# Reloading the transposed V rows in pieces from the sync queue during the embedding and QKV phase, instead of from the scalar queue after the barrier

A Trainium2 kernel in raw Bass, reviewed for correctness before it was run.

## The reference

~~~python
import numpy as np
import jax
import jax.numpy as jnp
def _softmax(x, axis=-1):
    return jax.nn.softmax(x, axis=axis)
def _gelu(x):
    return jax.nn.gelu(x, approximate=True)
def _silu(x):
    return jax.nn.silu(x)
def _sigmoid(x):
    return jax.nn.sigmoid(x)
def _layernorm(x, axis=-1, eps=1e-05):
    m = jnp.mean(x, axis=axis, keepdims=True)
    v = jnp.var(x, axis=axis, keepdims=True)
    return (x - m) / jnp.sqrt(v + eps)
def _scatter_add(tgt, idx, src, axis=0):
    return tgt.at[idx].add(src)
def _segment_sum(src, seg, n):
    return jax.ops.segment_sum(src, seg, n)
kernel_name = 'mk_early_fusion_embed_d1_tok_img768_r4_cdc8c9'
def setup_inputs(seed: int=0):
    np.random.seed(seed)
    _w = jnp.asarray
    def _rec_inputs():
        import jax
        import jax.numpy as jnp
        _rk = jax.random.key(seed)
        x = -0.000348323 + 0.999952 * jax.random.normal(jax.random.fold_in(_rk, 1), (64, 3, 96, 96), jnp.float32)
        x_txt = jax.random.randint(jax.random.fold_in(_rk, 51), (64, 32), 0, 12564, jnp.int32)
        return (x, x_txt)
    x, x_txt = _rec_inputs()
    def _L0_tok_setup():
        import jax, jax.numpy as jnp
        import numpy as np
        PATCH = 16
        EMBED = 192
        IMG = 96
        CH = 3
        NP_ = (IMG // PATCH) ** 2
        key = jax.random.key(seed)
        k1, k2, k3 = jax.random.split(key, 3)
        x = jax.random.normal(k1, (32, CH, IMG, IMG), dtype=jnp.float32)
        in_feat = PATCH * PATCH * CH
        lim = 1.0 / np.sqrt(in_feat)
        W = jax.random.uniform(k2, (EMBED, in_feat), dtype=jnp.float32, minval=-lim, maxval=lim)
        b = jax.random.uniform(k3, (EMBED,), dtype=jnp.float32, minval=-lim, maxval=lim)
        pos = jnp.zeros((1, NP_, EMBED), dtype=jnp.float32)
        return {'x': x, 'W': W, 'b': b, 'pos': pos}
    _L0_tok_all = _L0_tok_setup()
    _L0_tok_in = {k: v for k, v in _L0_tok_all.items() if k in ('W', 'b', 'pos')}
    del _L0_tok_all
    def _L0_txt_setup():
        import jax, jax.numpy as jnp
        import numpy as np
        VOCAB = 50257
        FRONT = 768
        EMBED = 192
        key = jax.random.key(seed)
        k1, k2, k3, k4, k5, k6 = jax.random.split(key, 6)
        idxs = jax.random.randint(k1, (4, 1024), 0, VOCAB, dtype=jnp.int64 if jax.config.jax_enable_x64 else jnp.int32)
        tok_embed = jax.random.normal(k2, (VOCAB, FRONT), dtype=jnp.float32)
        lim1 = 1.0 / np.sqrt(FRONT)
        W1 = jax.random.uniform(k3, (EMBED, FRONT), minval=-lim1, maxval=lim1, dtype=jnp.float32)
        b1 = jax.random.uniform(k4, (EMBED,), minval=-lim1, maxval=lim1, dtype=jnp.float32)
        lim2 = 1.0 / np.sqrt(EMBED)
        W2 = jax.random.uniform(k5, (EMBED, EMBED), minval=-lim2, maxval=lim2, dtype=jnp.float32)
        b2 = jax.random.uniform(k6, (EMBED,), minval=-lim2, maxval=lim2, dtype=jnp.float32)
        return {'idxs': idxs, 'tok_embed': tok_embed, 'W1': W1, 'b1': b1, 'W2': W2, 'b2': b2}
    _L0_txt_all = _L0_txt_setup()
    _L0_txt_in = {k: v for k, v in _L0_txt_all.items() if k in ('tok_embed', 'W1', 'b1', 'W2', 'b2')}
    del _L0_txt_all
    def _L0_attn_setup():
        import jax, jax.numpy as jnp
        import numpy as np
        NUM_HEADS = 12
        BITS_W = 8
        BITS_A = 8
        BITS_S = 4
        EPS = 1.1920928955078125e-07
        def fq_weight(w):
            qmin, qmax = (-2 ** (BITS_W - 1), 2 ** (BITS_W - 1) - 1)
            mn = jnp.minimum(w.min(axis=1, keepdims=True), 0.0)
            mx = jnp.maximum(w.max(axis=1, keepdims=True), 0.0)
            scale = jnp.maximum((mx - mn) / float(qmax - qmin), EPS)
            zp = qmin - jnp.round(mn / scale)
            wq = jnp.clip(jnp.round(w / scale) + zp, qmin, qmax)
            return (wq - zp) * scale
        def fq_act(x):
            qmin, qmax = (-2 ** (BITS_A - 1), 2 ** (BITS_A - 1) - 1)
            mn = jnp.minimum(x.min(), 0.0)
            mx = jnp.maximum(x.max(), 0.0)
            scale = jnp.maximum((mx - mn) / float(qmax - qmin), EPS)
            zp = qmin - jnp.round(mn / scale)
            xq = jnp.clip(jnp.round(x / scale) + zp, qmin, qmax)
            return ((xq - zp) * scale, scale)
        def int_log_softmax(x, scale):
            x_int = x / scale
            x_int = x_int - x_int.max(axis=-1, keepdims=True)
            x0, n = (-0.6931, 30)
            x0_int = jnp.floor(x0 / scale)
            x_int = jnp.maximum(x_int, n * x0_int)
            q = jnp.floor(x_int / x0_int)
            r = x_int - x0_int * q
            c0 = 0.35815147
            b_int = jnp.floor(0.96963238 / c0 / scale)
            c_int = jnp.floor(1.0 / c0 / (scale * scale))
            z = r * (r + b_int) + c_int
            exp_int = jnp.clip(jnp.floor(z * jnp.exp2(n - q)), 0.0, None)
            exp_sum = exp_int.sum(axis=-1, keepdims=True)
            sm = jnp.round(exp_sum / exp_int)
            big = jnp.floor(jnp.log2(sm))
            big = jnp.where(sm - jnp.exp2(big) >= jnp.exp2(big - 1.0), big + 1.0, big)
            mask = big >= float(2 ** BITS_S)
            qlog = jnp.clip(big, 0.0, float(2 ** BITS_S - 1))
            return jnp.where(mask, 0.0, jnp.exp2(-qlog))
        key = jax.random.key(seed)
        ks = jax.random.split(key, 5)
        B, N, C = (16, 577, 192)
        return {'x': jax.random.normal(ks[0], (B, N, C), jnp.float32), 'w_qkv': jax.random.normal(ks[1], (3 * C, C), jnp.float32) * 0.02, 'b_qkv': jax.random.normal(ks[2], (3 * C,), jnp.float32) * 0.02, 'w_proj': jax.random.normal(ks[3], (C, C), jnp.float32) * 0.02, 'b_proj': jax.random.normal(ks[4], (C,), jnp.float32) * 0.02}
    _L0_attn_all = _L0_attn_setup()
    _L0_attn_in = {k: v for k, v in _L0_attn_all.items() if k in ('w_qkv', 'b_qkv', 'w_proj', 'b_proj')}
    del _L0_attn_all
    def _L0_ffn_setup():
        import jax, jax.numpy as jnp
        import numpy as np
        B, T, C = (4, 512, 192)
        E, K = (8, 2)
        def _mlp(x, wfc, wproj):
            h = jnp.square(jax.nn.relu(x @ wfc))
            return h @ wproj
        key = jax.random.key(seed)
        ks = jax.random.split(key, 6)
        s = 0.02
        return {'x': jax.random.normal(ks[0], (B, T, C), jnp.float32), 'w_fc_sh': jax.random.normal(ks[1], (C, C), jnp.float32) * s, 'w_proj_sh': jax.random.normal(ks[2], (C, C), jnp.float32) * s, 'w1': jax.random.normal(ks[3], (E, C, C), jnp.float32) * s, 'w2': jax.random.normal(ks[4], (E, C, C), jnp.float32) * s, 'router_w': jax.random.normal(ks[5], (E, C), jnp.float32) * s, 'balance_bias': jnp.zeros((E,), jnp.float32)}
    _L0_ffn_all = _L0_ffn_setup()
    _L0_ffn_in = {k: v for k, v in _L0_ffn_all.items() if k in ('w_fc_sh', 'w_proj_sh', 'w1', 'w2', 'router_w', 'balance_bias')}
    del _L0_ffn_all
    return {'x': x, 'x_txt': x_txt, 'L0_tok_W': _L0_tok_in['W'], 'L0_tok_b': _L0_tok_in['b'], 'L0_tok_pos': _L0_tok_in['pos'], 'L0_txt_tok_embed': _L0_txt_in['tok_embed'], 'L0_txt_W1': _L0_txt_in['W1'], 'L0_txt_b1': _L0_txt_in['b1'], 'L0_txt_W2': _L0_txt_in['W2'], 'L0_txt_b2': _L0_txt_in['b2'], 'L0_attn_w_qkv': _L0_attn_in['w_qkv'], 'L0_attn_b_qkv': _L0_attn_in['b_qkv'], 'L0_attn_w_proj': _L0_attn_in['w_proj'], 'L0_attn_b_proj': _L0_attn_in['b_proj'], 'L0_ffn_w_fc_sh': _L0_ffn_in['w_fc_sh'], 'L0_ffn_w_proj_sh': _L0_ffn_in['w_proj_sh'], 'L0_ffn_w1': _L0_ffn_in['w1'], 'L0_ffn_w2': _L0_ffn_in['w2'], 'L0_ffn_router_w': _L0_ffn_in['router_w'], 'L0_ffn_balance_bias': _L0_ffn_in['balance_bias']}
def reference(x, x_txt, L0_tok_W, L0_tok_b, L0_tok_pos, L0_txt_tok_embed, L0_txt_W1, L0_txt_b1, L0_txt_W2, L0_txt_b2, L0_attn_w_qkv, L0_attn_b_qkv, L0_attn_w_proj, L0_attn_b_proj, L0_ffn_w_fc_sh, L0_ffn_w_proj_sh, L0_ffn_w1, L0_ffn_w2, L0_ffn_router_w, L0_ffn_balance_bias):
    import jax
    import jax.numpy as jnp
    def _L0_tok_ref(x, W, b, pos):
        import jax, jax.numpy as jnp
        import numpy as np
        PATCH = 16
        EMBED = 192
        IMG = 96
        CH = 3
        NP_ = (IMG // PATCH) ** 2
        B, C, H, Wd = x.shape
        hp, wp = (H // PATCH, Wd // PATCH)
        patches = x.reshape(B, C, hp, PATCH, wp, PATCH)
        patches = patches.transpose(0, 2, 4, 1, 3, 5).reshape(B, hp * wp, C * PATCH * PATCH)
        out = jnp.einsum('bnf,ef->bne', patches, W) + b + pos
        return out
    def _L0_txt_ref(idxs, tok_embed, W1, b1, W2, b2):
        import jax, jax.numpy as jnp
        import numpy as np
        VOCAB = 50257
        FRONT = 768
        EMBED = 192
        x = tok_embed[idxs]
        x = jnp.einsum('bsf,ef->bse', x, W1) + b1
        x = jax.nn.gelu(x, approximate=False)
        x = jnp.einsum('bse,oe->bso', x, W2) + b2
        return x
    def _L0_attn_ref(x, w_qkv, b_qkv, w_proj, b_proj):
        import jax, jax.numpy as jnp
        import numpy as np
        NUM_HEADS = 12
        BITS_W = 8
        BITS_A = 8
        BITS_S = 4
        EPS = 1.1920928955078125e-07
        def fq_weight(w):
            qmin, qmax = (-2 ** (BITS_W - 1), 2 ** (BITS_W - 1) - 1)
            mn = jnp.minimum(w.min(axis=1, keepdims=True), 0.0)
            mx = jnp.maximum(w.max(axis=1, keepdims=True), 0.0)
            scale = jnp.maximum((mx - mn) / float(qmax - qmin), EPS)
            zp = qmin - jnp.round(mn / scale)
            wq = jnp.clip(jnp.round(w / scale) + zp, qmin, qmax)
            return (wq - zp) * scale
        def fq_act(x):
            qmin, qmax = (-2 ** (BITS_A - 1), 2 ** (BITS_A - 1) - 1)
            mn = jnp.minimum(x.min(), 0.0)
            mx = jnp.maximum(x.max(), 0.0)
            scale = jnp.maximum((mx - mn) / float(qmax - qmin), EPS)
            zp = qmin - jnp.round(mn / scale)
            xq = jnp.clip(jnp.round(x / scale) + zp, qmin, qmax)
            return ((xq - zp) * scale, scale)
        def int_log_softmax(x, scale):
            x_int = x / scale
            x_int = x_int - x_int.max(axis=-1, keepdims=True)
            x0, n = (-0.6931, 30)
            x0_int = jnp.floor(x0 / scale)
            x_int = jnp.maximum(x_int, n * x0_int)
            q = jnp.floor(x_int / x0_int)
            r = x_int - x0_int * q
            c0 = 0.35815147
            b_int = jnp.floor(0.96963238 / c0 / scale)
            c_int = jnp.floor(1.0 / c0 / (scale * scale))
            z = r * (r + b_int) + c_int
            exp_int = jnp.clip(jnp.floor(z * jnp.exp2(n - q)), 0.0, None)
            exp_sum = exp_int.sum(axis=-1, keepdims=True)
            sm = jnp.round(exp_sum / exp_int)
            big = jnp.floor(jnp.log2(sm))
            big = jnp.where(sm - jnp.exp2(big) >= jnp.exp2(big - 1.0), big + 1.0, big)
            mask = big >= float(2 ** BITS_S)
            qlog = jnp.clip(big, 0.0, float(2 ** BITS_S - 1))
            return jnp.where(mask, 0.0, jnp.exp2(-qlog))
        B, N, C = x.shape
        H = NUM_HEADS
        hd = C // H
        attn_scale = hd ** (-0.5)
        y = x @ fq_weight(w_qkv).T + b_qkv
        y, _ = fq_act(y)
        qkv = y.reshape(B, N, 3, H, hd).transpose(2, 0, 3, 1, 4)
        q, k, v = (qkv[0], qkv[1], qkv[2])
        attn = jnp.einsum('bhnd,bhmd->bhnm', q, k) * attn_scale
        attn, s_attn = fq_act(attn)
        attn = int_log_softmax(attn, s_attn)
        o = jnp.einsum('bhnm,bhmd->bhnd', attn, v)
        o = o.transpose(0, 2, 1, 3).reshape(B, N, C)
        o, _ = fq_act(o)
        o = o @ fq_weight(w_proj).T + b_proj
        o, _ = fq_act(o)
        return o
    def _L0_ffn_ref(x, w_fc_sh, w_proj_sh, w1, w2, router_w, balance_bias):
        import jax, jax.numpy as jnp
        import numpy as np
        B, T, C = (4, 512, 192)
        E, K = (8, 2)
        def _mlp(x, wfc, wproj):
            h = jnp.square(jax.nn.relu(x @ wfc))
            return h @ wproj
        Bx, Tx, Cx = x.shape
        shared = _mlp(x, w_fc_sh, w_proj_sh)
        xf = x.reshape(-1, Cx)
        logits = xf.astype(jnp.float32) @ router_w.T
        scores = jax.nn.sigmoid(logits)
        _, idx = jax.lax.top_k(scores + balance_bias, K)
        tw = jnp.take_along_axis(scores, idx, axis=-1)
        tw = tw / (tw.sum(-1, keepdims=True) + 1e-20)
        combine = (jax.nn.one_hot(idx, E, dtype=tw.dtype) * tw[..., None]).sum(1)
        h = jnp.square(jax.nn.relu(jnp.einsum('nc,ech->neh', xf, w1)))
        y = jnp.einsum('neh,ehc->nec', h, w2)
        routed = jnp.einsum('nec,ne->nc', y, combine)
        return shared + routed.reshape(Bx, Tx, Cx)
    h = _L0_tok_ref(x, L0_tok_W, L0_tok_b, L0_tok_pos)
    h = jnp.concatenate([h, _L0_txt_ref(x_txt, L0_txt_tok_embed, L0_txt_W1, L0_txt_b1, L0_txt_W2, L0_txt_b2)], axis=1)
    h = h + _L0_attn_ref(_layernorm(h, axis=-1), L0_attn_w_qkv, L0_attn_b_qkv, L0_attn_w_proj, L0_attn_b_proj)
    h = h + _L0_ffn_ref(_layernorm(h, axis=-1), L0_ffn_w_fc_sh, L0_ffn_w_proj_sh, L0_ffn_w1, L0_ffn_w2, L0_ffn_router_w, L0_ffn_balance_bias)
    return h
_drawn_inputs = setup_inputs
def setup_inputs(seed=0):
    import zlib
    import numpy as np
    out = dict(_drawn_inputs(seed))
    spreads = {'L0_tok_pos': (0.0, 0.1), 'L0_ffn_balance_bias': (0.0, 0.1)}
    factors = {'L0_txt_b1': 4.728, 'L0_attn_b_qkv': 4.367}
    for name, (base, spread) in spreads.items():
        noise = np.random.default_rng([zlib.crc32(name.encode()), seed]).standard_normal(out[name].shape)
        drawn = base * np.exp(spread * noise) if base else spread * noise
        out[name] = jnp.asarray(drawn.astype(out[name].dtype))
    for name, factor in factors.items():
        out[name] = (out[name] * factor).astype(out[name].dtype)
    return out
~~~

## The kernel before

This version passed the check below.

Parts that the change does not touch are left out, as marked.

~~~python
import math
from contextlib import ExitStack
import concourse.bass as bass
from concourse import mybir
F32 = mybir.dt.float32
F16 = mybir.dt.float16
BF16 = mybir.dt.bfloat16
I16 = mybir.dt.int16
U16 = mybir.dt.uint16
I32 = mybir.dt.int32
ALU = mybir.AluOpType
ACT = mybir.ActivationFunctionType
X = mybir.AxisListType.X
XY = mybir.AxisListType.XY
RMAX = bass.bass_isa.ReduceOp.max
P = 128
B = 64
C = 192
C1 = C - P
GRID = 6
PATCH = 16
NI = GRID * GRID
NT = 32
N = NI + NT
T = B * N
TT = T // P
H = 12
HD = C // H
MW = 6356
PAIRS = H // 2
NQ = 64
NL = N - NQ
FRONT = 768
KC = FRONT // P
SLOTS = 2 * PAIRS + 1
LEFT = 10
P_UNIT = 2.0 ** -111
F_UNIT = 2.0 ** 112 * (4.0 / 3.0) * (1.0 - 2.0 ** -9) * (1.0 + 2.0 ** -18)
QKW = 3 * NQ + N
E = 8
U = (E + 1) * C
UC = (U + P - 1) // P
TOP = 2
W2N = (E + 1) * 2 * C
WB = 2 * 2 * P + 2 * C
TILE = 256
ROUTED = TOP * T // TILE + E - 1
CAP = T + TILE
XROWS = E * CAP + (E - 1) * TILE
XW = 2 * C
WINDOWS = [(0, 5), (5, 12), (12, 17)]
SHARED_FIRST = 10
PAIRN = TT // 2
X_UNIT = 1024.0
H_UNIT = 2.0 ** -25
EPS_LN = 1e-5
EPS_Q = 1.1920928955078125e-07
MAGIC = 12582912.0
LN_EXP_SET = "natural_log_exp_and_others"
# ... lines 60 to 77 left out
def program(nc, x, x_txt, tok_W, tok_b, tok_pos, embed, W1, b1, W2, b2, w_qkv, b_qkv, w_proj, b_proj,
            w_fc_sh, w_proj_sh, w1, w2, router_w, balance_bias, ident_c, headmask_c, select_c, lower_c, out):
    ctx = ExitStack()
    with ctx:
        def sb(name, shape, dt=F32):
            return ctx.enter_context(nc.sbuf_tensor(name, shape, dt))
        sems = {}
        def sem(name):
            if name not in sems:
                sems[name] = ctx.enter_context(nc.semaphore(name))
# ... lines 88 to 103 left out
        h_dram = nc.dram_tensor("h_rows", [T, C], F32, kind="Internal").ap()
        v_dram = nc.dram_tensor("v_rows", [N, B, C], F32, kind="Internal").ap()
        w_dram = nc.dram_tensor("w_split", [P, 2 * (E + 1) * WB], F16, kind="Internal").ap()
        xg = nc.dram_tensor("x_by_expert", [XROWS, XW], F16, kind="Internal").ap()
        yg = nc.dram_tensor("y_by_tile", [ROUTED * TILE, C], F32, kind="Internal").ap()
# ... lines 109 to 111 left out
        M = sb("M", [P, MW])
        ps = ctx.enter_context(nc.psum_tensor("ps", [P, 8, 512], F32))
        used = [0]
        def misc(words, dt=F32, rows=P):
# ... lines 116 to 118 left out
            v = M[0:rows, a:a + words]
            return v if dt == F32 else v.bitcast(dt)
        ident = sb("ident", [P, P])
        ident_b = sb("ident_b", [P, P], BF16)
# ... lines 123 to 144 left out
        WROWS = [([(0, P, 0)], 0), ([(C, P, 0)], P), ([(P, C1, 0), (C + P, C1, C1)], 2 * P),
                 ([(2 * C, 96, 0)], 2 * C), ([(2 * C + 96, 96, 0)], 2 * C + 96),
                 ([(3 * C, 96, 0)], 0), ([(3 * C + 96, 96, 0)], 96)]
        WJ = [(parts[-1][1] + parts[-1][2], at) for parts, at in WROWS]
# ... lines 149 to 151 left out
        wpb1 = misc(C // 2, BF16)
        wscale = misc(8)
        vrow = misc(C)
        prow = misc(C)
        bprow = misc(C)
        bvrow = misc(C)
        yqk = R0[:, 0:3 * T].rearrange("p (k t) -> p k t", k=3)
        yv = R1[0:N, :].rearrange("p (b c) -> p b c", b=B)
        vst = R1[:, 10624:10624 + 2 * 3 * C].rearrange("p (a i c) -> p a i c", a=2, i=3)
        xT = R2[:, 0:3 * T // 2].bitcast(F16).rearrange("p (k t) -> p k t", k=3)
        XR1 = 6
        xf1 = R0[:, 14592:14592 + XR1 * C].rearrange("p (a c) -> p a c", a=XR1)
        x16 = R0[:, 15744:15744 + XR1 * C].bitcast(F16).rearrange("p (a c) -> p a c", a=XR1)
        NX = 16 + 4 * GRID
        mv = R0[:, 16896:16896 + 2 * NX].rearrange("p (i s) -> p i s", s=2)
        rs = R0[:, 16976:16976 + 3 * NX].rearrange("p (k i) -> p k i", k=3)
        bst = R0[:, 17096:17096 + 6 * NX].rearrange("p (i s) -> p i s", s=6)
        ext = R2[:, 15744:15744 + 2 * 56].rearrange("p (m k) -> p m k", m=2)
        bv_row = R2[0:3, 16144:16144 + C]
        bv_high = R2[0:3, 16336:16336 + C // 2].bitcast(BF16)
        bv_three = R2[0:3, 16432:16432 + C // 2].bitcast(BF16)
        ones_three = R2[0:3, 16528:16528 + P // 2].bitcast(BF16)
        bv_mask = R2[0:3, 16592:16594]
        STEPS = 29
        XSTEP = [k // 2 for k in range(16)] + [6 * q + 8 + w // 3 for q in range(3) for w in range(6)] + [23, 23, 23, 25, 25, 25]
        UNITS_AT = {2: 0, 3: 1, 4: 2, 5: 3, 6: 4, 7: 5, 10: 8, 11: 9, 16: 10, 17: 11, 22: 12, 23: 13, 24: 6, 25: 14, 26: 7, 27: 15}
        UNIT_ORDER = [UNITS_AT[k] for k in sorted(UNITS_AT)]
        LN_TILES = [(0, 16), (16, 22), (22, 28), (28, 34), (34, 37), (37, 40)]
        LN_STEP = [-1, 6, 12, 18, 21, 24]
        WSTEP = [9, 12, 13, 18, 19, 21]
        def x_rows(x):
            return P if x < 16 else 96
        def x_batch(x):
            return [x < b for _, b in LN_TILES].index(True)
        def x_cols(x):
            a = P * x if x < 16 else 16 * P + 96 * (x - 16)
            return slice(a, a + x_rows(x))
        def unit_tiles(u):
            return range(2 * u, 2 * u + 2) if u < 8 else range(16 + 3 * (u - 8), 19 + 3 * (u - 8))
        def unit_cols(u):
            t = unit_tiles(u)
            return slice(x_cols(t[0]).start, x_cols(t[-1]).stop)
        def v_items(u):
            return [t[k:k + 2] for t in (unit_tiles(u),) for k in range(0, len(t), 2)]
        def v_done(e):
            return sum(len(v_items(UNIT_ORDER[k])) for k in range(e))
        def v_stores(e):
            return 16 * sum(2 if UNIT_ORDER[k] < 8 else 3 for k in range(e % 2, e, 2))
        def item(e, i):
            return 3 * e + v_done(e) + i
        def item_bank(e, i):
            return 5 + item(e, i) % 3
        def item_before(e, i):
            k = item(e, i) - 3
            o = [item(n, 0) <= k for n in range(16)].count(True) - 1
# ... lines 207 to 210 left out
        VQ = R0[0:N, 0:B * C // 2].bitcast(BF16).rearrange("p (b c) -> p b c", b=B)
        QTW = 2 * NQ + NL + N
        qt = R0[:, 3 * T:3 * T + 4 * 8 * QTW // 2].bitcast(F16).rearrange("p (a k b w) -> p a k b w", a=2, k=2, b=8)
        vt = R0[0:N, B * C // 2:B * C].bitcast(F16).rearrange("p (b c) -> p b c", b=B)
        CW = SLOTS * N
# ... lines 216 to 221 left out
        rmq = misc(32 * (SLOTS + 1) // 2, F16).rearrange("p (g s) -> p g s", g=32)
        hstage = M[0:96, mb:mb + 2 * 1152].rearrange("p (a w c) -> p a w c", a=2, w=GRID)
        posb = M[0:96, mb + 2304:mb + 2304 + GRID * C].rearrange("p (w c) -> p w c", w=GRID)
        assert mb + 3456 <= used[0]
        oT = [R1[:, 0:T], R1[0:C1, T:2 * T]]
        w0 = [B * C // 2]
        def r0(words, dt=F32):
# ... lines 229 to 231 left out
            v = R0[:, a:a + words]
            return v if dt == F32 else v.bitcast(dt)
        w1_ = [2 * T]
        def r1(words, dt=F32):
# ... lines 236 to 238 left out
            v = R1[:, a:a + words]
            return v if dt == F32 else v.bitcast(dt)
        def slots(v):
            return v.rearrange("p (s k) -> p s k", k=N)
        Dq = [slots(r0(CW // 2 + N // 2, F16)) for _ in range(2)]
        Qq = [r0(CW // 2, F16) for _ in range(2)]
        PW = r0(CW // 2, I16)
        wv = [slots(r0(CW)) for _ in range(2)]
        L = [slots(r0(CW)) for _ in range(2)]
# ... lines 248 to 250 left out
        PT = [r1(SLOTS * P // 2, BF16)[0:N].rearrange("p (s q) -> p s q", s=SLOTS) for _ in range(2)]
        ident_h = r1(P // 2, F16)
        minus_a = r1(P // 2, F16)
        S = misc(3 * 2 * SLOTS).rearrange("p (a k s) -> p a k s", a=2, k=3)
# ... lines 255 to 264 left out
        PARTS = [(0, 4, 0), (2, 3, 8)]
# ... lines 266 to 268 left out
        HALVES = [range(0, 7), range(7, SLOTS)]
        pPT = ps[0:N, 4, 0:7 * P // 2].bitcast(BF16).rearrange("p (s q) -> p s q", s=7)
        rem = ps[:, 6:8, :].rearrange("p a c -> p (a c)")[:, 0:CW]
        REM = [slice(0, 512), slice(512, CW)]
# ... lines 273 to 275 left out
        WS = (E + 1) * WB
        hf = R2[:, WS:WS + TT * C].rearrange("p (i c) -> p i c", i=TT)
        w2_ = [WS + TT * C]
        def r2(words, dt=F32):
# ... lines 280 to 282 left out
            v = R2[:, a:a + words]
            return v if dt == F32 else v.bitcast(dt)
        o16 = [R1[:, 8704 + 512 * k:8704 + 512 * (k + 1)].bitcast(F16).rearrange("p (h t) -> p h t", h=2) for k in range(2)]
        q16 = r2(3 * C, F16).rearrange("p (a i c) -> p a i c", a=3, i=2)
# ... lines 287 to 291 left out
        XS = R0[:, T + TT * C:T + TT * C + 3 * T // 2].bitcast(F16).rearrange("p (k t) -> p k t", k=3)
        ZT = R0[:, 0:XW].bitcast(F16).rearrange("p (a c) -> p a c", a=2)
# ... lines 294 to 310 left out
        WN = 1152
# ... lines 312 to 315 left out
        WCH = [w1a[:, WN * k:WN * (k + 1)] for k in range(3)] + [w2f[:, WN * k:WN * (k + 1)] for k in range(3)]
        WCH_DMAS = [4, 8, 4, 2, 2, 2]
        wsplit = R2[:, 0:WS].bitcast(F16)
        ws = [R2[:, WS // 2 * k:WS // 2 * (k + 1)].bitcast(F16) for k in range(2)]
        NQE = 3 * E
# ... lines 321 to 355 left out
        EMBED_TURNS = len(turns)
        for j, (m, at) in enumerate(WJ):
            d0, d1, end = (wqT0, wqT1, 2 * P) if j < 5 else (wpb0, wpb1, C)
            turn([(wq_rows[0:m, j, 0:P], m, 0)], P, m, d0[:, at:at + m])
            turn([(wq_rows[0:m, j, P:end], m, 0)], end - P, m, d1[0:end - P, at:at + m])
        for j, row in ((3, vrow), (4, vrow), (5, prow), (6, prow)):
            turn([(None, j, 0)], P, 96, row[:, (1 - j % 2) * 96:(2 - j % 2) * 96])
        wready = []
        OPARTS = [(0, 14, 0, True), (0, 14, 0, False), (14, 26, 0, True), (14, 26, 0, False),
                  (0, 14, 1, True), (0, 14, 1, False), (14, 28, 1, True), (14, 28, 1, False),
                  (26, 32, 0, True), (26, 32, 0, False), (28, 32, 1, True), (28, 32, 1, False)]
        OCH = [slice(t, min(t + 512, T)) for t in range(0, T, 512)]
        WBLK = [slice(2 * a, 2 * b) for a, b in WINDOWS]
        SEQ = [("s", i) for i in range(SHARED_FIRST)] + [("r", t) for t in range(ROUTED)] + [("s", i) for i in range(SHARED_FIRST, PAIRN)]
        UNITS = len(SEQ)
        LAG = 3
        READY = [(TOP * P * w.stop + E * (TILE - 1)) // TILE for w in WBLK[:-1]] + [ROUTED]
        def window_of(i):
            return [i < b for _, b in WINDOWS].index(True)
        def shared_up_to(u):
            return sum(kind == "s" for kind, _ in SEQ[:u])
        def routed_up_to(u):
            return sum(kind == "r" for kind, _ in SEQ[:u])
        COMBINE_AT = []
        for i in range(PAIRN):
            free = SHARED_FIRST + READY[window_of(i)] + LAG + 5
            COMBINE_AT.append(max(free, COMBINE_AT[-1] + 1.5 if i else 0))
        COMBINE_AT = [math.ceil(at) for at in COMBINE_AT]
        STEPS = max(UNITS + LAG + 1, COMBINE_AT[-1] + 3)
# ... lines 385 to 389 left out
        QKPARTS = [(yqk[:, 0].rearrange("p (b n) -> p b n", n=N), yqk[:, 1].rearrange("p (b n) -> p b n", n=N),
# ... lines 391 to 396 left out
        def _(sp):
# ... lines 398 to 403 left out
            for j, (parts, _) in enumerate(WROWS):
                for o, m, p0 in parts:
                    src = w_qkv[o:o + m, :] if o < 3 * C else w_proj[o - 3 * C:o - 3 * C + m, :]
                    sp.dma_start(wq_rows[p0:p0 + m, j, 0:C], src).then_inc(sem("wq_rows"), 16)
                    sp.dma_start(wq_rows[p0:p0 + m, j, C:2 * P], src[:, P:C]).then_inc(sem("wq_rows"), 16)
# ... lines 409 to 411 left out
            for b in range(16):
                sp.dma_start(posb[GRID * b:GRID * (b + 1), :, :],
                             tok_pos.rearrange("o (h w) c -> (o h) w c", w=GRID)).then_inc(sem("bias_rows"), 16)
            xv = x.rearrange("b c (h r) w -> c b h (r w)", h=GRID)
            def load_images(q):
                for c in range(3):
# ... lines 418 to 444 left out
            def store_split(k):
                sp.wait_ge(sem("w_low"), k + 1)
                for hl_ in range(2):
                    to = w_dram[:, hl_ * 2 * WS // 2:(hl_ + 1) * 2 * WS // 2].rearrange("p (e x) -> p e x", x=WB)
                    if k < 3:
                        src = wst[:, k % 2, hl_, :].rearrange("p (e c) -> p e c", c=C)
                        for a in range(2):
                            lo, hi = max(6 * k, (E + 1) * a), min(6 * k + 6, (E + 1) * (a + 1))
                            if lo < hi:
                                e, s_ = slice(lo - (E + 1) * a, hi - (E + 1) * a), slice(lo - 6 * k, hi - 6 * k)
                                sp.dma_start(to[:, e, 2 * P * a:2 * P * a + C], src[:, s_, :]).then_inc(sem(f"w_stored{k % 2}"), 16)
                                sp.dma_start(to[:, e, 2 * P * a + C:2 * P * (a + 1)], src[:, s_, P:C]).then_inc(sem(f"w_stored{k % 2}"), 16)
                    else:
                        sp.dma_start(to[:, 3 * (k - 3):3 * (k - 2), 4 * P:WB],
                                     wst[:, k % 2, hl_, :].rearrange("p (e c) -> p e c", c=2 * C)).then_inc(sem(f"w_stored{k % 2}"), 16)
            def store_image(q):
                sp.wait_ge(sem("h_added"), 16 + GRID * (q + 1))
                sp.dma_start(hv[16 * q:16 * q + 16, 0:NI, :].rearrange("b (h w) c -> b h (w c)", w=GRID),
                             hstage[:, q % 2].rearrange("p w c -> p (w c)")).then_inc(sem(f"h_stored{q % 2}"), 16)
            def store_v(e):
                u = UNIT_ORDER[e]
                sp.wait_ge(sem("v_scaled"), v_done(e + 1))
                if u < 8:
                    for k, t in enumerate(unit_tiles(u)):
                        sp.dma_start(v_dram[NI:N, 4 * t:4 * t + 4, :].rearrange("n b c -> b n c"), vst[:, e % 2, k, :]).then_inc(sem(f"v_saved{e % 2}"), 16)
                else:
                    q, half = divmod(u - 8, 2)
                    for w in range(3):
                        sp.dma_start(v_dram[0:NI, 16 * q:16 * q + 16, :].rearrange("(h w) b c -> b h w c", w=GRID)[:, :, 3 * half + w, :],
                                     vst[0:96, e % 2, w, :]).then_inc(sem(f"v_saved{e % 2}"), 16)
            for s in range(STEPS + 1):
                if s in (5, 11):
                    sp.wait_ge(sem("by_patch"), s + 1)
                    load_images(2 + s // 6)
                if s - 2 in WSTEP:
                    store_split(WSTEP.index(s - 2))
                if s in (7, 13, 19, 25):
                    store_image(s // 6 - 1)
                if s - 1 in UNITS_AT:
                    store_v(UNIT_ORDER.index(UNITS_AT[s - 1]))
            sp.wait_ge(sem("t_stored"), 16 * 16)
            for a in range(2):
                sp.wait_ge(sem(f"h_stored{a}"), 32)
                sp.wait_ge(sem(f"v_saved{a}"), v_stores(16 + a))
                sp.wait_ge(sem(f"w_stored{a}"), 16 * sum(WCH_DMAS[a::2]))
            barrier(sp, "sp")
            def load_seqs(par, b, n):
                sp.dma_start(st0[:, par, 0:n], QK0[:, b, :]).then_inc(sem(f"st_qk{par}"), 16)
                sp.dma_start(st1[:, par, 0:n, 0:3 * NQ], QK1[0:C1, b, 0:3 * NQ]).then_inc(sem(f"st_qk{par}"), 16)
                sp.dma_start(st1[:, par, 0:n, 3 * NQ:QKW], QK1[C1:P, b, 3 * NQ:QKW]).then_inc(sem(f"st_qk{par}"), 16)
            def load_four(g, par, half):
                if par == 0:
                    sp.wait_ge(sem("qk_whole"), half + 1)
                    sp.wait_ge(sem("qk_chunk"), half + 1)
                else:
                    wait(sp, "scored", (g - 1) * 2)
                load_seqs(par, bass.ds(g * 4, 4), 4)
            def load_two(g, par, half):
                wait(sp, "scored", 32 + g - 1)
                load_seqs(par, bass.ds(g * 2, 2), 2)
            pipeline(sp, [(load_four, 0)], 16)
            barrier(sp, "sp")
            def spread_v(g, par, half):
                wait(sp, "o_summed", g - 1)
                for b in range(2):
                    for a in range(2):
                        sp.dma_start(stv[:, par, b, a].rearrange("p (j h d) -> p j h d", h=2, d=HD)[:, :, a, :],
                                     VQ[:, bass.ds(g * 2 + b, 1), :].rearrange("p o (j h d) -> p (o j) h d", h=2, d=HD)[:, :, a, :]).then_inc(sem(f"v_spread{par}"), 16)
            def load_rest(g, par, half):
                if not (isinstance(g, int) and g == 31):
                    return
                for k in range(2):
# ... lines 517 to 557 left out
        def _(pool):
# ... lines 559 to 571 left out
            def by_patch(n):
                q, wp = divmod(n, GRID)
                pool.wait_ge(sem(f"ximg{q % 2}"), 48 * (q // 2 + 1))
                if n >= 3:
                    pool.wait_ge(sem("pat_psum"), 16 + n - 2)
                pool.tensor_copy(xp[n % 3].rearrange("p c (r v) -> p c r v", v=PATCH),
                                 ximg[:, q % 2].rearrange("p c (r w v) -> p c r w v", w=GRID, v=PATCH)[:, :, :, wp, :]).then_inc(sem("by_patch"), 1)
            by_patch(0)
            by_patch(1)
            for s in range(STEPS):
                if s + 2 < 4 * GRID:
                    by_patch(s + 2)
            reduce_pair(Q_MX, "q_minmax")
# ... lines 585 to 611 left out
            pool.memset(ZT, 0.0).then_inc(sem("zeros"), 1)
            for w, (first, end) in enumerate(WINDOWS):
                pool.wait_ge(sem("slots"), w + 1)
                for n in range(2 * first, 2 * end):
                    for k in range(TOP):
                        pool.indirect_dma_start(xg, bass.IndirectOffsetOnAxis(ap=slot[:, n, k:k + 1], axis=0), rows2[:, n, :], None).then_inc(sem("scattered"), 16)
            pool.wait_ge(sem("y_slots"), 1)
            for i in range(PAIRN):
                ready = READY[window_of(i)]
                for a in range(4):
                    pool.wait_ge(sem(f"yr{a}"), 16 * len(range(a, ready, 4)))
                wait(pool, "combined", i - 3)
                for j in range(2):
# ... lines 625 to 628 left out
        def _(act):
# ... lines 630 to 644 left out
            def gelu(t, par, half):
                act.wait_ge(sem("z_psum"), t + 1)
                wait(act, "h_out", t - 1)
                for m in range(2):
                    last = act.activation(zT[:, par, m, :], ps[0:96, 6 + par, m * P:(m + 1) * P], ACT.Gelu, bias=biases[0:96, m:m + 1])
# ... lines 650 to 652 left out
            def turned_patches(n):
                act.wait_ge(sem("pat_psum"), 16 + n + 1)
                act.wait_ge(sem("h_out"), 16 + n - 1)
                copy(patT[:, n % 2, 0:576].rearrange("p (a f) -> p a f", a=2), ps[:, 0:2, 0:288]).then_inc(sem("patT_a"), 1)
            def split_high(k):
                raw = WCH[k]
                act.wait_ge(sem("w_unit"), 1)
                wait(act, f"w_stored{k % 2}", 16 * sum(WCH_DMAS[k % 2:k:2]))
                chain(act, "scalar_step", ident_(raw, raw, scale=s1(W_S1 if k < 3 else W_S2)))
                copy(wst[:, k % 2, 0, :], raw).then_inc(sem("w_high"), 1)
            def roots(k):
# ... lines 664 to 666 left out
            def normal(x):
                n = x_rows(x)
                h = tstage[x] if x < 16 else hstage[:, (x - 16) // GRID % 2, (x - 16) % GRID, :]
                act.wait_ge(sem("ln_done"), x_batch(x) + 1)
                wait(act, "x_low", x - XR1 + 1)
# ... lines 672 to 682 left out
            def evac_qk(e):
                u = UNIT_ORDER[e]
                for j in range(3):
                    act.wait_ge(sem("qk_psum"), e * 3 + j + 1)
                    y = yqk[:, j, :].rearrange("p (b n) -> p b n", n=N)
                    o = ps[:, item_bank(e, j), :]
                    if u < 8:
                        y, o = y[:, 8 * u:8 * u + 8, NI:N], o[:, 0:2 * P].rearrange("p (b n) -> p b n", n=NT)
                    else:
                        q, half = divmod(u - 8, 2)
                        y = y[:, 16 * q:16 * q + 16, 0:NI].rearrange("p b (h w) -> p b h w", w=GRID)[:, :, :, 3 * half:3 * half + 3]
                        o = o[:, 0:288].rearrange("p (w b h) -> p b h w", w=3, h=GRID)
                    ident_(y, o, scale=wscale[:, j:j + 1], bias=biases[:, 2 + j:3 + j]).then_inc(sem("qk_stored"), 1)
            roots(0)
            for s in range(STEPS):
                if s < 4 * GRID:
                    turned_patches(s)
                if s == 0:
                    act.wait_ge(sem("bias_later"), 16 * 6)
                    act.wait_ge(sem("rw_psum"), 1)
                    act.wait_ge(sem("w_unit"), 1)
                    chain(act, "scalar_step", ident_(rwT, ps[:, 7, 0:2 * E].rearrange("p (k e) -> p k e", k=2), scale=s1(W_S3)))
                    copy(rws[0], rwT).then_inc(sem("rw_high"), 1)
                if s >= 1 and s - 1 in LN_STEP[:-1]:
                    roots(LN_STEP.index(s - 1))
                for x in range(NX):
                    if XSTEP[x] == s:
                        normal(x)
                for x in range(NX):
                    if XSTEP[x] == s:
                        x_high(x)
                if s in WSTEP:
                    split_high(WSTEP.index(s))
                for x in range(NX):
                    if XSTEP[x] == s - 1:
                        x_out(x)
                if s == 6:
                    act.wait_ge(sem("t_stored"), 16 * 16)
                if s == LN_STEP[-1]:
                    roots(len(LN_STEP) - 1)
                if s in UNITS_AT:
                    evac_qk(UNIT_ORDER.index(UNITS_AT[s]))
            barrier(act, "act")
            def load_v(q):
                act.dma_start(yv[:, 16 * q:16 * q + 16, :], v_dram[:, 16 * q:16 * q + 16, :]).then_inc(sem("v_in"), 16)
            def to_halves(c):
                par = c % 2
                wait(act, "qk_chunk", c - 1)
                wait(act, "qk_whole", c - 1)
                b8 = slice(c * 8, c * 8 + 8)
                for k, (q, _, _, rows, _) in enumerate(QKPARTS):
                    last = ident_(qt[rows, par, k, :, 2 * NQ:2 * NQ + NL], q[rows, b8, NQ:N], scale=sc[rows, Q_INV:Q_INV + 1], bias=sc[rows, T2:T2 + 1])
                last.then_inc(sem("left_added"), 1)
                for k, (q, kk, _, rows, krows) in enumerate(QKPARTS):
                    t = qt[:, par, k]
                    for dst, src, r, scale in ((t[rows, :, 0:NQ], q[rows, b8, 0:NQ], rows, Q_EV),
                                               (t[rows, :, NQ:2 * NQ], q[rows, b8, 0:NQ], rows, Q_OD),
                                               (t[krows, :, 2 * NQ + NL:QTW], kk[krows, b8, :], krows, Q_INV)):
                        last = ident_(dst, src, scale=sc[r, scale:scale + 1], bias=sc[r, T2:T2 + 1])
                    last.then_inc(sem("q_added"), 1)
            for q in range(4):
                load_v(q)
            for c in range(8):
                to_halves(c)
            act.wait_ge(sem("qk_whole"), 8)
            act.wait_ge(sem("qk_chunk"), 8)
            act.wait_ge(sem("v_in"), 16 * 4)
            for n in range(2):
                bs = slice(32 * n, 32 * n + 32)
                ident_(vt[:, bs, :], yv[:, bs, :], scale=s1(Q_INV, N), bias=s1(T2, N)).then_inc(sem("v_added"), 1)
            barrier(act, "act")
            ident_(rmq[:, :, :], rowmax[:, :, :], scale=s1(A_KK), bias=s1(A_M16)).then_inc(sem("rmq"), 1)
            def squares(g, par, half):
                for k, cols in enumerate(REM):
                    act.wait_ge(sem("rem"), g * 2 + k + 1)
                    act.activation(rem[:, cols], rem[:, cols], ACT.Square, bias=s1(A_BH)).then_inc(sem("sq"), 1)
            def log_weights(g, par, half):
                act.wait_ge(sem("w"), g + 1)
                wait(act, "ratio", g - 1)
                act.activation(flat(L[par]), flat(wv[par]), ACT.Ln, scale=s1(A_LN)).then_inc(sem("log_w"), 1)
            def log_sums(g, par, half):
                act.wait_ge(sem("wsum"), g + 1)
                act.activation(S[:, par, 1, :], S[:, par, 0, :], ACT.Ln, scale=s1(A_LN)).then_inc(sem("log_sum"), 1)
            def ratios(g, par, half):
                act.wait_ge(sem("relative"), g + 1)
                wait(act, "rounded", g - 1)
                act.activation(whole[par], flat(L[par]), ACT.Exp, scale=-1.0).then_inc(sem("ratio"), 1)
            def evac_pt(g, par, k):
                act.wait_ge(sem("pt_psum"), g * 2 + k + 1)
                if k == 0:
                    wait(act, "o_summed", g - 1)
                h = HALVES[k]
                copy(PT[par][:, h.start:h.stop, :], pPT[:, 0:len(h), :]).then_inc(sem("PT"), 1)
            def evac_first(g, par, half):
                evac_pt(g, par, 0)
# ... lines 778 to 813 left out
            def x2_window(w):
                first, end = WINDOWS[w]
                for i in range(first, end + 1):
                    if i < end:
                        x2_high(i)
                    if i > first:
                        x2_out(i - 1)
            for i in range(8):
# ... lines 822 to 865 left out
        def _(dve):
# ... lines 867 to 895 left out
            dve.wait_ge(sem("bias_rows"), 16 * 18)
            for wp in range(GRID):
                last = tt(posb[:, wp, :], posb[:, wp, :], brow[0:96, 0, :], ALU.add)
            ch(last)
# ... lines 900 to 923 left out
            def text_h(t, par, half):
                dve.wait_ge(sem("h_out"), t + 1)
                tt(tstage[t], ps[:, 4 + par, 0:C], brow[:, 1, :], ALU.add).then_inc(sem("h_added"), 1)
                tile_stats(t, tstage[t])
            wmx = extr.rearrange("p m k g -> p (m k g)")
            def weight_extreme(k):
# ... lines 930 to 934 left out
                elif k < 7:
                    dve.tensor_reduce(wmx[:, k:k + 1], w2f[:, WN * (k - 4):WN * (k - 3)], X, ALU.max, apply_absolute_value=True).then_inc(sem("w_extreme"), 1)
                else:
                    dve.tensor_reduce(wmx[0:E, 7:8], rw_rows, X, ALU.max, apply_absolute_value=True).then_inc(sem("w_extreme"), 1)
                    dve.wait_ge(sem("w_extreme"), 8)
# ... lines 940 to 973 left out
            def ln_deviation(k):
# ... lines 975 to 979 left out
                dve.drain().then_inc(sem("ln_done"), 1)
            for n in range(EMBED_TURNS, len(turns)):
                _, rows, cols, dst = turns[n]
                dve.wait_ge(sem("w_psum"), n + 1)
# ... lines 984 to 994 left out
            def image_h(n):
                q, wp = divmod(n, GRID)
                dve.wait_ge(sem("h_out"), 16 + n + 1)
                if q >= 2 and wp == 0:
                    dve.wait_ge(sem(f"h_stored{q % 2}"), 16 * (q // 2))
                    dve.wait_ge(sem("xn"), 16 + GRID * (q - 1))
                tt(hstage[:, q % 2, wp, :], ps[0:96, 2 + n % 2, 0:C], posb[:, wp, :], ALU.add).then_inc(sem("h_added"), 1)
                tile_stats(16 + n, hstage[:, q % 2, wp, :])
# ... lines 1003 to 1019 left out
            def scale_v(e):
                u = UNIT_ORDER[e]
                n = x_rows(unit_tiles(u)[0])
                wait(dve, f"v_saved{e % 2}", v_stores(e))
                for k, tiles_ in enumerate(v_items(u)):
                    dve.wait_ge(sem("v_psum"), v_done(e) + k + 1)
                    m = len(tiles_)
                    col = 32 + u if u < 8 else 40 + 2 * (u - 8) + k
                    dve.tensor_tensor_reduce(out=vst[0:n, e % 2, 2 * k:2 * k + m], in0=ps[0:n, item_bank(e, 3 + k), 0:m * C].rearrange("p (i c) -> p i c", i=m),
                                             in1=vrow[0:n].unsqueeze(1).to_broadcast([n, m, C]), scale=1.0, scalar=-3e38, op0=ALU.mult, op1=ALU.max,
                                             accum_out=ext[0:n, 0, col:col + 1]).then_inc(sem("v_scaled"), 1)
            def extremes_qkv(e):
                u = UNIT_ORDER[e]
                dve.wait_ge(sem("qk_stored"), e * 3 + 3)
                dve.wait_ge(sem("v_scaled"), v_done(e + 1))
                y = yqk.rearrange("p k (b n) -> p k b n", n=N)
                if u < 8:
                    qk = y[:, :, 8 * u:8 * u + 8, NI:N]
                    dve.tensor_reduce(ext[:, 0, u:u + 1], qk, mybir.AxisListType.XYZ, ALU.max)
                    dve.tensor_reduce(ext[:, 1, u:u + 1], qk, mybir.AxisListType.XYZ, ALU.min)
                    dve.tensor_reduce(ext[:, 1, 32 + u:33 + u], vst[:, e % 2, 0:2], XY, ALU.min).then_inc(sem("qkv_extremes"), 1)
                else:
                    q, half = divmod(u - 8, 2)
                    for j in range(3):
                        qk = y[:, j, 16 * q:16 * q + 16, 0:NI].rearrange("p b (h w) -> p b h w", w=GRID)[:, :, :, 3 * half:3 * half + 3]
                        col = 8 + 3 * (u - 8) + j
                        dve.tensor_reduce(ext[:, 0, col:col + 1], qk, mybir.AxisListType.XYZ, ALU.max)
                        dve.tensor_reduce(ext[:, 1, col:col + 1], qk, mybir.AxisListType.XYZ, ALU.min)
                    col = 40 + 2 * (u - 8)
                    dve.tensor_reduce(ext[0:96, 1, col:col + 1], vst[0:96, e % 2], XY, ALU.min).then_inc(sem("qkv_extremes"), 1)
            def split_low(k):
                dve.wait_ge(sem("w_high"), k + 1)
# ... lines 1052 to 1054 left out
            for s in range(STEPS + 1):
                if s >= 1 and s - 1 in LN_STEP[:-1]:
                    ln_deviation(LN_STEP.index(s - 1))
                for x in range(NX):
                    if XSTEP[x] == s:
                        x_low(x)
                if 1 <= s <= 4 * GRID:
                    image_h(s - 1)
                if s in LN_STEP:
                    ln_variance(LN_STEP.index(s))
                if s == 0:
                    v_ratio()
# ... lines 1067 to 1069 left out
                if s - 1 in WSTEP:
                    split_low(WSTEP.index(s - 1))
                if s - 1 in UNITS_AT:
                    extremes_qkv(UNIT_ORDER.index(UNITS_AT[s - 1]))
                if s == LN_STEP[-1]:
                    ln_deviation(len(LN_STEP) - 1)
                if s in UNITS_AT:
                    scale_v(UNIT_ORDER.index(UNITS_AT[s]))
            dve.wait_ge(sem("qkv_extremes"), 16)
            def scale_of(mx, nmn, s, inv, capm):
                ch(tt(s1(T0), s1(mx), s1(nmn), ALU.add))
# ... lines 1081 to 1191 left out
            def distances(g, par, half):
                dve.wait_ge(sem("scored"), 32 + g + 1)
                wait(dve, "rem", g * 2 - 2)
                D = Dq[par]
# ... lines 1196 to 1200 left out
            def clamp(g, par, half):
                dve.wait_ge(sem("dist"), g + 1)
                D = flat(Dq[par][:, 0:SLOTS])
# ... lines 1204 to 1228 left out
            omx = extr.rearrange("p m k g -> p (m k g)")
            def output_extreme(first, last, m, largest):
                k = OPARTS.index((first, last, m, largest)) // 2
                r, part = C1 if m else P, oT[m][:, first * 2 * N:last * 2 * N]
                dve.wait_ge(sem("o_out"), last)
                to = omx[0:r, k + (0 if largest else 6):k + (1 if largest else 7)]
                dve.tensor_reduce(to, part, X, ALU.max if largest else ALU.min, negate=not largest).then_inc(sem("o_extreme"), 1)
            def early_extremes(g, par, half):
                if isinstance(g, int) and g == 30:
# ... lines 1238 to 1244 left out
            for part in OPARTS[3:]:
                output_extreme(*part)
            dve.wait_ge(sem("o_extreme"), len(OPARTS))
            ch(dve.tensor_reduce(sc[:, O_MX:O_MX + 2], omx[:, 0:12].rearrange("p (m k) -> p m k", m=2), X, ALU.max))
            ch(ts(sc[:, O_MX:O_MX + 2], sc[:, O_MX:O_MX + 2], 0.0, None, ALU.max))
# ... lines 1250 to 1313 left out
            def x2_low(i):
# ... lines 1315 to 1317 left out
                tt(r[:, :, 2 * P:2 * C], f[:, :, 0:P], r[:, :, 0:P], ALU.subtract).then_inc(sem("rows2"), 1)
            def residuals(first, end):
                for i in range(first, end + 1):
                    if i < end:
# ... lines 1322 to 1474 left out
        def _(pe):
# ... lines 1476 to 1478 left out
            pe.wait_ge(sem("w_rows"), 48)
            def turn_weights(first, end):
                for n in range(first, end):
                    pieces, rows, cols, dst = turns[n]
# ... lines 1483 to 1488 left out
                    last.then_inc(sem("w_psum"), 1)
                pe.wait_ge(sem("w_turned"), end)
            turn_weights(0, EMBED_TURNS)
            def turn_text(t, par, half):
# ... lines 1493 to 1506 left out
            def times_w2(t, par, half):
                pe.wait_ge(sem("zT"), t + 1)
                wait(pe, "h_added", t - 1)
                for m in range(2):
                    last = mm(ps[:, 4 + par, 0:C], zT[:, par, m, :], w2T[:, m, :], m == 0, m == 1)
                last.then_inc(sem("h_out"), 1)
            pipeline(pe, [(turn_text, 0), (times_w1, 1), (times_w2, 2)], 16)
            pe.wait_ge(sem("patT_a"), 16)
# ... lines 1515 to 1529 left out
            def times_w(n):
                pe.wait_ge(sem("patT_a"), 16 + n + 1)
                pe.wait_ge(sem("h_added"), 16 + n - 1)
                for k in range(KC):
                    last = mm(ps[0:96, 2 + n % 2, 0:C], patT[:, n % 2, k * 96:(k + 1) * 96], tokT[:, k, :], k == 0, k == KC - 1)
                last.then_inc(sem("h_out"), 1)
            def turn_x(x):
                pe.wait_ge(sem("x_low"), x + 1)
                n = x_rows(x)
                first = XSTEP.index(XSTEP[x])
                wait(pe, "xT", first)
                o = ps[:, 4, :].bitcast(F16)[:, 3 * n * (x - first):3 * n * (x - first + 1)]
                for k, at in enumerate((0, 2 * P, P)):
# ... lines 1543 to 1612 left out
            def remainders(g, par, half):
                pe.wait_ge(sem("quot"), g + 1)
                wait(pe, "w", g)
                D = flat(Dq[par][:, 0:SLOTS])
# ... lines 1617 to 1767 left out
_INS = ['x', 'x_txt', 'L0_tok_W', 'L0_tok_b', 'L0_tok_pos', 'L0_txt_tok_embed', 'L0_txt_W1', 'L0_txt_b1', 'L0_txt_W2',
# ... lines 1769 to 1786 left out
def kernel(**inputs):
# ... lines 1788 to 1793 left out
    for name, a in [(n, inputs[n]) for n in _INS] + list(constants().items()):
        a = _np.ascontiguousarray(a)
        arrays[f"in_{name}_dram"] = a
        args.append(nc.dram_tensor(f"in_{name}_dram", a.shape, _mybir.dt.from_np(a.dtype), kind="ExternalInput").ap())
    args.append(nc.dram_tensor("out_0_dram", (B, N, C), _mybir.dt.float32, kind="ExternalOutput").ap())
# ... lines 1799 to 1802 left out
~~~

## The change

The V projection is written to `v_dram` unit by unit and read back with positions on partitions into `yv`. The change issues that read-back as five DMAs on the sync engine during the embedding pipeline. Each piece starts once its batches have been stored and the part of `R1` it lands in is free, so the transfers overlap compute. The scalar engine then only waits on `v_in` before it adds the quantisation offset.

~~~diff
--- before.py
+++ after.py
@@ -175,8 +175,9 @@
         STEPS = 29
         XSTEP = [k // 2 for k in range(16)] + [6 * q + 8 + w // 3 for q in range(3) for w in range(6)] + [23, 23, 23, 25, 25, 25]
         UNITS_AT = {2: 0, 3: 1, 4: 2, 5: 3, 6: 4, 7: 5, 10: 8, 11: 9, 16: 10, 17: 11, 22: 12, 23: 13, 24: 6, 25: 14, 26: 7, 27: 15}
         UNIT_ORDER = [UNITS_AT[k] for k in sorted(UNITS_AT)]
+        V_LOADS = [(20, 11, 24, 32), (24, 11, 6, 24), (26, 13, 32, 48), (26, 13, 0, 6), (None, 15, 48, B)]
         LN_TILES = [(0, 16), (16, 22), (22, 28), (28, 34), (34, 37), (37, 40)]
         LN_STEP = [-1, 6, 12, 18, 21, 24]
         WSTEP = [9, 12, 13, 18, 19, 21]
         def x_rows(x):
@@ -471,12 +472,24 @@
                     q, half = divmod(u - 8, 2)
                     for w in range(3):
                         sp.dma_start(v_dram[0:NI, 16 * q:16 * q + 16, :].rearrange("(h w) b c -> b h w c", w=GRID)[:, :, 3 * half + w, :],
                                      vst[0:96, e % 2, w, :]).then_inc(sem(f"v_saved{e % 2}"), 16)
+            def load_v(first, end, unit):
+                for a in range(2):
+                    sp.wait_ge(sem(f"v_saved{a}"), v_stores(unit + 1 - (unit + 1 - a) % 2))
+                sp.dma_start(yv[:, first:end, :], v_dram[:, first:end, :]).then_inc(sem("v_in"), 16)
             for s in range(STEPS + 1):
                 if s in (5, 11):
                     sp.wait_ge(sem("by_patch"), s + 1)
                     load_images(2 + s // 6)
+                for at, unit, first, end in V_LOADS:
+                    if s == at:
+                        if end == 48:
+                            for a in range(2):
+                                sp.wait_ge(sem(f"w_stored{a}"), 16 * sum(WCH_DMAS[a::2]))
+                        if first == 0:
+                            sp.wait_ge(sem("h_out"), 16 + 4 * GRID)
+                        load_v(first, end, UNIT_ORDER.index(unit) if unit < 15 else 15)
                 if s - 2 in WSTEP:
                     store_split(WSTEP.index(s - 2))
                 if s in (7, 13, 19, 25):
                     store_image(s // 6 - 1)
@@ -484,10 +497,10 @@
                     store_v(UNIT_ORDER.index(UNITS_AT[s - 1]))
             sp.wait_ge(sem("t_stored"), 16 * 16)
             for a in range(2):
                 sp.wait_ge(sem(f"h_stored{a}"), 32)
-                sp.wait_ge(sem(f"v_saved{a}"), v_stores(16 + a))
-                sp.wait_ge(sem(f"w_stored{a}"), 16 * sum(WCH_DMAS[a::2]))
+            sp.wait_ge(sem("qkv_extremes"), 16)
+            load_v(48, B, 15)
             barrier(sp, "sp")
             def load_seqs(par, b, n):
                 sp.dma_start(st0[:, par, 0:n], QK0[:, b, :]).then_inc(sem(f"st_qk{par}"), 16)
                 sp.dma_start(st1[:, par, 0:n, 0:3 * NQ], QK1[0:C1, b, 0:3 * NQ]).then_inc(sem(f"st_qk{par}"), 16)
@@ -722,10 +735,8 @@
                     roots(len(LN_STEP) - 1)
                 if s in UNITS_AT:
                     evac_qk(UNIT_ORDER.index(UNITS_AT[s]))
             barrier(act, "act")
-            def load_v(q):
-                act.dma_start(yv[:, 16 * q:16 * q + 16, :], v_dram[:, 16 * q:16 * q + 16, :]).then_inc(sem("v_in"), 16)
             def to_halves(c):
                 par = c % 2
                 wait(act, "qk_chunk", c - 1)
                 wait(act, "qk_whole", c - 1)
@@ -739,15 +750,13 @@
                                                (t[rows, :, NQ:2 * NQ], q[rows, b8, 0:NQ], rows, Q_OD),
                                                (t[krows, :, 2 * NQ + NL:QTW], kk[krows, b8, :], krows, Q_INV)):
                         last = ident_(dst, src, scale=sc[r, scale:scale + 1], bias=sc[r, T2:T2 + 1])
                     last.then_inc(sem("q_added"), 1)
-            for q in range(4):
-                load_v(q)
             for c in range(8):
                 to_halves(c)
             act.wait_ge(sem("qk_whole"), 8)
             act.wait_ge(sem("qk_chunk"), 8)
-            act.wait_ge(sem("v_in"), 16 * 4)
+            act.wait_ge(sem("v_in"), 16 * len(V_LOADS))
             for n in range(2):
                 bs = slice(32 * n, 32 * n + 32)
                 ident_(vt[:, bs, :], yv[:, bs, :], scale=s1(Q_INV, N), bias=s1(T2, N)).then_inc(sem("v_added"), 1)
             barrier(act, "act")
~~~

## The check

The check is the build for the chip, then a run in the instruction-level simulator with its race detector on. The run must end, and the outputs must be finite and agree with the reference within bounds. The ways it can end:

A. it passes
B. a data race: two accesses to the same memory (SBUF, PSUM or DRAM) that nothing orders, a PSUM bank conflict among them
C. a semaphore race: a wait that different increments can meet, or an increment or clear that is not ordered with a wait and can change what the wait sees
D. deadlock or hang: instructions wait on each other for ever, whether the build finds the cycle, the simulator stops, or the run times out
E. NaN or inf turns up in an output or on the way
F. wrong values: finite, but they differ from the reference by more than the check allows
G. a read of memory that was never written or still holds another tile's data, or an access out of bounds
H. the build refuses the kernel: no space, an operand or instruction that the hardware rules do not allow, or a check of the builder such as low-precision accumulation
I. the chip stops the program with an error

## The review, before the run

**Which stores each load waits for (highest risk).** `store_v(e)` writes `v_dram` and increments `v_saved{e % 2}`. `v_stores(e)` sums over `range(e % 2, e, 2)`, so it counts stores of parity `e % 2` strictly before `e`. `scale_v` relies on exactly that exclusion.

The new `load_v` waits for `v_stores(unit + 1 - (unit + 1 - a) % 2)`, where `unit` is a position in `UNIT_ORDER`. That order is 0,1,2,3,4,5,8,9,10,11,12,13,6,14,7,15.

- Position 9 (unit 11): for a=0 it is `v_stores(10)`, evens 0..8, which is right. For a=1 it is `v_stores(9)`, odds 1..7, so position 9 itself is missing.
- Position 11 (unit 13): for a=1 it is `v_stores(11)`, odds 1..9, so position 11 is missing.
- Position 15: for a=1 it is `v_stores(15)`, odds 1..13, so position 15 is missing. The removed code waited for `v_stores(16 + a)`, which is `v_stores(17)` for a=1 and includes it.

Rounding goes down where it must go up: the needed argument is `unit + 2` for the parity of `unit`.

The missing stores hold the data being loaded:
- Unit 11 is q=1, half=1 and writes batches 16..31. The loads of 24..32 (s=20) and 6..24 (s=24) read them.
- Unit 13 writes batches 32..47, read by the load of 32..48.
- Unit 15 writes batches 48..63, read by the last load.

**Could another wait order them?**
- The store of position 9 is issued at s=18. Until the load at s=20, SP waits only on `h_added` and on this short `v_saved` count.
- DVE waits for position 9 in `scale_v(11)` at step 23. SP learns of that through `store_v(11)` at s=24, which follows the loads in the loop body.
- At the end, `qkv_extremes` 16 proves only that DVE finished its reductions. It does not cover the store DMA.
- Both DMAs are issued from SP, but the Trainium skill's DMA page says DMAs on one queue are not ordered by issue. For this store and the load that reads it back, a completion semaphore is the only ordering.

**SBUF under the last load.** `yv[:, 48:64]` covers R1 columns 9216..12288. `vst` covers 10624..11776, and its parity-1 half is 11200..11776. The position-15 store may still be reading that half when the load overwrites it on partitions 0..67. This is a second unordered pair from the same short wait. `qkv_extremes` does protect DVE's reads of `vst`.

**Other R1 reuse.**
- Columns 0..1152 wait for `h_out` 40, the last image matmul. That fits a weight tile of 6×192 words there.
- Columns 1152..4608 load at s=24, after `store_split(5)` at s=23 waited for `w_low` 6.
- Columns 4608..6144 load at s=20, after `w_low` 3 was seen at s=15.
- Columns 6144..9216 wait for all `w_stored`, and all six splits are issued by s=23.
- The declarations of these tiles are not shown, so the occupants are inferred from widths.

**Counts of `v_in`.** Four loads run in the loop. The `None` entry never matches `s`, and one explicit load follows. Five loads give 80, equal to `16 * len(V_LOADS)`. Their batch ranges 24–32, 6–24, 32–48, 0–6 and 48–64 cover all 64 once.

**Deadlock.** At s=26, `h_out` 40 needs no later SP work. `scale_v(12)` needs position 10, stored at s=23. `scale_v(15)` needs position 13, stored at s=26. `qkv_extremes` 16 follows `scale_v(15)` and needs no load. Safe.

**Short semaphore waits.** `scale_v(9)` already required `v_stores(9)` before store 9 was issued, so the SP wait on that parity adds no order. It is not met ambiguously.

**Shapes, dtypes, numerics.** Both sides are the same [68, n, 192] F32 slices. The arithmetic is unchanged, and ACT still waits for `v_in` before reading `yv`.

Least trusted place: the `wait_ge` on `v_saved{a}` inside `load_v`.

Chances: A 5%, B 88%, C 3%, D 1%, E 0.5%, F 1%, G 1%, H 0.4%, I 0.1%.

Forecast: B

## The result

The version failed with a data race.

~~~text
RaceCondition: Single-core race (core 0)
READ(v_rows) without proper synchronization with prior op WRITE(v_rows) that updates v_saved1 to 160, but this READ only waited on v_saved1 >= 144. Both are SDMA packets (numbered per (queue, engine) ring, over the whole run, in the order their producers registered them): prior is packets on HWDGE queue of SP (qSPDynamicHW) engines 0,1,2,3,4,5,6,7,8,9,10,11,12,13,14,15 (#131 on engine 0); current is packets on HWDGE queue of SP (qSPDynamicHW) engines 0,1,2,3 (#135 on engine 0): the two DMAs spray these bytes over their engines differently (or the simulator does not know which engine moves whic [cut]
Prior Instruction I-216 :  SP DMACopy wait:S[v_scaled]>=14 out=[dt.float32@v_rows_set+39936:[[192, 16], [73728, 6], [1, 192]]] in=[dt.float32@R1_set+11200:[[12288, 96], [1, 1], [1, 192]]] queue=qSPDynamicHW mode=Copy oob_is_err=True cce_op=AluOpType.bypass single_packet=False ant_dge_precooked=False  update:S[v_saved1]+=16
Current Instruction I-223 :  SP DMACopy wait:S[v_saved1]>=144 out=[dt.float32@R1_set+4608:[[12288, 68], [1, 1536]]] in=[dt.float32@v_rows_set+4608:[[12288, 68], [1, 1536]]] queue=qSPDynamicHW mode=Copy oob_is_err=True cce_op=AluOpType.bypass single_packet=False ant_dge_precooked=True  update:S[v_in]+=16
~~~

## The repair

A later version passed the same check. Against the failing version:

~~~diff
--- before.py
+++ after.py
@@ -170,19 +170,19 @@
         bv_row = R2[0:3, 16144:16144 + C]
         bv_high = R2[0:3, 16336:16336 + C // 2].bitcast(BF16)
         bv_three = R2[0:3, 16432:16432 + C // 2].bitcast(BF16)
         ones_three = R2[0:3, 16528:16528 + P // 2].bitcast(BF16)
         bv_mask = R2[0:3, 16592:16594]
         STEPS = 29
         XSTEP = [k // 2 for k in range(16)] + [6 * q + 8 + w // 3 for q in range(3) for w in range(6)] + [23, 23, 23, 25, 25, 25]
         UNITS_AT = {2: 0, 3: 1, 4: 2, 5: 3, 6: 4, 7: 5, 10: 8, 11: 9, 16: 10, 17: 11, 22: 12, 23: 13, 24: 6, 25: 14, 26: 7, 27: 15}
         UNIT_ORDER = [UNITS_AT[k] for k in sorted(UNITS_AT)]
-        V_LOADS = [(20, 11, 24, 32), (24, 11, 6, 24), (26, 13, 32, 48), (26, 13, 0, 6), (None, 15, 48, B)]
+        V_LOADS = [(20, 11, 24, 32), (24, 12, 6, 24), (26, 6, 32, 48), (26, 6, 0, 6), (None, 15, 48, B)]
         LN_TILES = [(0, 16), (16, 22), (22, 28), (28, 34), (34, 37), (37, 40)]
         LN_STEP = [-1, 6, 12, 18, 21, 24]
         WSTEP = [9, 12, 13, 18, 19, 21]
         def x_rows(x):
             return P if x < 16 else 96
         def x_batch(x):
             return [x < b for _, b in LN_TILES].index(True)
         def x_cols(x):
             a = P * x if x < 16 else 16 * P + 96 * (x - 16)
@@ -469,19 +469,19 @@
                     for k, t in enumerate(unit_tiles(u)):
                         sp.dma_start(v_dram[NI:N, 4 * t:4 * t + 4, :].rearrange("n b c -> b n c"), vst[:, e % 2, k, :]).then_inc(sem(f"v_saved{e % 2}"), 16)
                 else:
                     q, half = divmod(u - 8, 2)
                     for w in range(3):
                         sp.dma_start(v_dram[0:NI, 16 * q:16 * q + 16, :].rearrange("(h w) b c -> b h w c", w=GRID)[:, :, 3 * half + w, :],
                                      vst[0:96, e % 2, w, :]).then_inc(sem(f"v_saved{e % 2}"), 16)
             def load_v(first, end, unit):
                 for a in range(2):
-                    sp.wait_ge(sem(f"v_saved{a}"), v_stores(unit + 1 - (unit + 1 - a) % 2))
+                    sp.wait_ge(sem(f"v_saved{a}"), v_stores(unit + 1 + (unit + 1 - a) % 2))
                 sp.dma_start(yv[:, first:end, :], v_dram[:, first:end, :]).then_inc(sem("v_in"), 16)
             for s in range(STEPS + 1):
                 if s in (5, 11):
                     sp.wait_ge(sem("by_patch"), s + 1)
                     load_images(2 + s // 6)
                 for at, unit, first, end in V_LOADS:
                     if s == at:
                         if end == 48:
                             for a in range(2):
~~~

## Which parts matter

Each of these was run through the same check:

- only the part of the repair at lines 179 to 179 (from `V_LOADS = [(20, 11, 24, 32), (24, 11, 6, 24), (26, 13, 32, 48), (26, 1`) of the failing version: failed with a data race, as before
- only the part of the repair at lines 478 to 478 (from `sp.wait_ge(sem(f"v_saved{a}"), v_stores(unit + 1 - (unit + 1 - a) % 2)`) of the failing version: passed the check

## Why

**The fault.** In the added `load_v`, this wait asks for too few stores of one parity:

`sp.wait_ge(sem(f"v_saved{a}"), v_stores(unit + 1 - (unit + 1 - a) % 2))`

`v_stores(e)` sums over `range(e % 2, e, 2)`, so it stops before `e`. To include the store at position `unit`, the argument for that parity must be `unit + 2`. The expression rounds `unit + 1` down to the wanted parity, which gives `unit`.

**The arithmetic of the message.** The first entry of `V_LOADS` is `(20, 11, 24, 32)`, and `UNIT_ORDER.index(11)` is 9.

- For a=0 the argument is 10: even positions 0 to 8, which is enough.
- For a=1, `(10 - 1) % 2` is 1, so the argument is 9: positions 1, 3, 5 and 7. These are units 1, 3, 5 and 9, with 2 + 2 + 2 + 3 stores. That is 9 × 16 = 144, the wait in the message.

Position 9 adds three stores and takes `v_saved1` to 160, 176 and 192. The prior operation raises it to 160, so it is the first of them. Its offset 39936 is 3 × 12288 + 16 × 192, which is row 3, batch 16: unit 11 with w=0. Its `v_scaled` wait of 14 is `v_done(10)`, six text units with one item and four image units with two.

The current operation writes R1 from column 4608 for 1536 words, which is batches 24 to 31. The store covers batches 16 to 31, so the two overlap. SP issues the store at s=18 and the load at s=20, and no wait between them covers position 9.

**Other places with the same arithmetic.** By the code, the 6..24 load, the 32..48 load and the final load are short in the same way. The final load also writes over the odd half of `vst`, which position 15's store may still be reading. The load of batches 0..6 needs only units 0, 8 and 9, whose stores the wait does cover. The tool reported one pair, so none of these is shown by a run.

**The repair.** Line 478 turns the minus into a plus: `v_stores(unit + 1 + (unit + 1 - a) % 2)`. For position 9 and a=1 this is `v_stores(11)`, which is 192. For position 15 it is `v_stores(17)`, the count that the removed `v_stores(16 + a)` had asked for. This is a cure: no later store on `v_saved1` is issued before the load at s=20, so 192 can arrive there only when every wanted store has landed.

The run with only this line passed. The run with only the `V_LOADS` line failed as before, which follows from the code, since the s=20 entry is unchanged. Moving 11 to 12 and 13 to 6 shifts those entries to positions 10 and 12. Under the old formula that would have covered units 11 and 13, but not the first or the last load. With line 478 repaired, it only makes the loads wait for every store issued so far. The check does not need it.

**Not settled.** No run shows whether the unordered read would have returned stale values, or how many further pairs the detector would have named.

## On a chip

Yes, it could do harm: the load could read rows of `v_dram` that the store has not yet written and pass stale V on. The Trainium skill's DMA page says that a DMA reading what an earlier one writes can see stale data even on the same queue, and that nothing orders DMAs across engines; here the store uses 16 engines and the load four. How often it would happen is not shown; besides the short `v_saved` waits, the only wait on SP between the two DMAs is the one on `h_added` in `store_image` at s=19.

## The review in hindsight

The review was right, and the message names the pair it put first. The deciding step was evaluating the expression with real positions: "For a=1 it is `v_stores(9)`, odds 1..7, so position 9 itself is missing." It then mapped position 9 to unit 11 and batches 16..31, and looked for another wait that could order the two. It traced `scale_v(11)` and `store_v(11)` and saw that the latter follows the load at s=24. It also gave the right argument, `unit + 2` for the parity of `unit`, which is what the repair computes.

There is one thin spot. Under "Short semaphore waits" it checked only one parity at one position. At s=24 the `v_saved0` wait is `v_stores(10)` while position 10's stores, issued at s=23, may be in flight on the same semaphore. The same holds at s=26 for position 12. Both are safe, because `scale_v` of the later position waits for the earlier count before that store is issued, but the review did not work this out. The forecast did not depend on it.

## What to carry to other kernels

When a wait count comes from a helper that sums one parity or residue, work out whether its bound is exclusive and put real indices through it for each parity, above all the one whose last member is the data being read. When a blanket wait at a barrier is replaced by earlier, narrower waits, check that the last of them still equals the removed one: here `v_stores(16 + a)` became `v_stores(15)` for a=1. A store and a later read of its bytes on one queue are not ordered by issue, so a read-back through DRAM has to be ordered behind the completion of every store it overlaps.
